# Attention phase: ordering of the start-up constant fills on the Pool engine

A Trainium2 kernel in raw Bass, reviewed for correctness before it was run.

## The reference

~~~python
import numpy as np
import jax
import jax.numpy as jnp
def _softmax(x, axis=-1):
    return jax.nn.softmax(x, axis=axis)
def _gelu(x):
    return jax.nn.gelu(x, approximate=True)
def _silu(x):
    return jax.nn.silu(x)
def _sigmoid(x):
    return jax.nn.sigmoid(x)
def _layernorm(x, axis=-1, eps=1e-05):
    m = jnp.mean(x, axis=axis, keepdims=True)
    v = jnp.var(x, axis=axis, keepdims=True)
    return (x - m) / jnp.sqrt(v + eps)
def _scatter_add(tgt, idx, src, axis=0):
    return tgt.at[idx].add(src)
def _segment_sum(src, seg, n):
    return jax.ops.segment_sum(src, seg, n)
kernel_name = 'mk_decoder_postln_d1_seqx_r4_6032bb'
def setup_inputs(seed: int=0):
    np.random.seed(seed)
    _w = jnp.asarray
    def _rec_inputs():
        import jax
        import jax.numpy as jnp
        _rk = jax.random.key(seed)
        x = -0.000125 + 0.9999 * jax.random.normal(jax.random.fold_in(_rk, 1), (4, 512, 512), jnp.float32)
        _lenS = 512 - jax.random.randint(jax.random.fold_in(_rk, 7), (4,), 0, max(1, 512 // 4) + 1, jnp.int32)
        _lenS2 = 512 - jax.random.randint(jax.random.fold_in(_rk, 8), (4,), 0, max(1, 512 // 4) + 1, jnp.int32)
        itok_BxS_13_99985 = jax.random.randint(jax.random.fold_in(_rk, 11), (4, 512), 13, 99986, jnp.int32)
        _ctx_2048P = jax.random.normal(jax.random.fold_in(_rk, 12), (4, 16, 512), jnp.float32)
        _ctx_2048c = jax.random.dirichlet(jax.random.fold_in(_rk, 512), 0.3 * jnp.ones((16,), jnp.float32), (4, 512))
        _ctx_2048t = jnp.einsum('bsk,bkd->bsd', _ctx_2048c, _ctx_2048P)
        _ctx_2048t = _ctx_2048t * jax.lax.rsqrt(jnp.mean(jnp.square(_ctx_2048t)) + 1e-12) * 0.953939
        ctx_2048 = 6.82029e-06 + 0.0200006 * (_ctx_2048t + 0.3 * jax.random.normal(jax.random.fold_in(_rk, 612), (4, 512, 512), jnp.float32))
        return (x, itok_BxS_13_99985, ctx_2048)
    x, itok_BxS_13_99985, ctx_2048 = _rec_inputs()
    def _L0_attn_setup():
        import jax, jax.numpy as jnp
        import numpy as np
        HEADS = 16
        key = jax.random.key(seed)
        ks = jax.random.split(key, 5)
        B, T, D = (2, 512, 512)
        s = 0.02
        return {'x': jax.random.normal(ks[0], (B, T, D), dtype=jnp.float32), 'Wq': jax.random.normal(ks[1], (D, D), dtype=jnp.float32) * s, 'Wk': jax.random.normal(ks[2], (D, D), dtype=jnp.float32) * s, 'Wv': jax.random.normal(ks[3], (D, D), dtype=jnp.float32) * s, 'Wo': jax.random.normal(ks[4], (D, D), dtype=jnp.float32) * s}
    _L0_attn_all = _L0_attn_setup()
    _L0_attn_in = {k: v for k, v in _L0_attn_all.items() if k in ('Wq', 'Wk', 'Wv', 'Wo')}
    del _L0_attn_all
    def _L0_xattn_setup():
        import jax, jax.numpy as jnp
        import numpy as np
        B, S, D = (4, 1024, 512)
        E = 4
        F = 2048 // E
        VOCAB = 25000
        key = jax.random.key(seed)
        k1, k2, k3, k4, k5 = jax.random.split(key, 5)
        hidden_states = jax.random.normal(k1, (B, S, D), dtype=jnp.float32)
        token_ids = jax.random.randint(k2, (B, S), 0, VOCAB, dtype=jnp.int64)
        Wg = jax.random.normal(k3, (E, F, D), dtype=jnp.float32) * 0.02
        Wu = jax.random.normal(k4, (E, F, D), dtype=jnp.float32) * 0.02
        Wd = jax.random.normal(k5, (E, D, F), dtype=jnp.float32) * 0.02
        return {'hidden_states': hidden_states, 'token_ids': token_ids, 'Wg': Wg, 'Wu': Wu, 'Wd': Wd}
    _L0_xattn_all = _L0_xattn_setup()
    _L0_xattn_in = {k: v for k, v in _L0_xattn_all.items() if k in ()}
    del _L0_xattn_all
    def _L0_ffn_setup():
        import jax, jax.numpy as jnp
        import numpy as np
        def _sparsify_2to4(h):
            B, S, I = h.shape
            g = h.reshape(B, S, I // 4, 4)
            a = jnp.abs(g)
            _, idx = jax.lax.top_k(a, 2)
            pos = jnp.arange(4)
            mask = (pos == idx[..., 0:1]) | (pos == idx[..., 1:2])
            return (g * mask.astype(g.dtype)).reshape(B, S, I)
        key = jax.random.key(seed)
        k1, k2, k3, k4 = jax.random.split(key, 4)
        B, S, H, I = (4, 512, 512, 2048)
        x = jax.random.normal(k1, (B, S, H), dtype=jnp.float32)
        w_gate = jax.random.normal(k2, (H, I), dtype=jnp.float32) / np.sqrt(H)
        w_up = jax.random.normal(k3, (H, I), dtype=jnp.float32) / np.sqrt(H)
        w_down = jax.random.normal(k4, (I, H), dtype=jnp.float32) / np.sqrt(I)
        return {'x': x, 'w_gate': w_gate, 'w_up': w_up, 'w_down': w_down}
    _L0_ffn_all = _L0_ffn_setup()
    _L0_ffn_in = {k: v for k, v in _L0_ffn_all.items() if k in ('w_gate', 'w_up', 'w_down')}
    del _L0_ffn_all
    return {'x': x, 'itok_BxS_13_99985': itok_BxS_13_99985, 'ctx_2048': ctx_2048, 'L0_attn_Wq': _L0_attn_in['Wq'], 'L0_attn_Wk': _L0_attn_in['Wk'], 'L0_attn_Wv': _L0_attn_in['Wv'], 'L0_attn_Wo': _L0_attn_in['Wo'], 'L0_ffn_w_gate': _L0_ffn_in['w_gate'], 'L0_ffn_w_up': _L0_ffn_in['w_up'], 'L0_ffn_w_down': _L0_ffn_in['w_down']}
def reference(x, itok_BxS_13_99985, ctx_2048, L0_attn_Wq, L0_attn_Wk, L0_attn_Wv, L0_attn_Wo, L0_ffn_w_gate, L0_ffn_w_up, L0_ffn_w_down):
    import jax
    import jax.numpy as jnp
    def _L0_attn_ref(x, Wq, Wk, Wv, Wo):
        import jax, jax.numpy as jnp
        import numpy as np
        HEADS = 16
        B, T, _ = x.shape
        H = HEADS
        Dh = Wq.shape[1] // H
        q = (x @ Wq).reshape(B, T, H, Dh)
        k = (x @ Wk).reshape(B, T, H, Dh)
        v = (x @ Wv).reshape(B, T, H, Dh)
        scores = jnp.einsum('bthd,bshd->bhts', q, k)
        mask = jnp.tril(jnp.ones((T, T), dtype=scores.dtype))
        scores = scores * mask
        attn = jax.nn.softmax(scores / T ** 0.5, axis=-1)
        out = jnp.einsum('bhts,bshd->bthd', attn, v).reshape(B, T, H * Dh)
        return out @ Wo
    def _L0_xattn_ref(hidden_states, token_ids, Wg, Wu, Wd):
        import jax, jax.numpy as jnp
        import numpy as np
        B, S, D = (4, 1024, 512)
        E = 4
        F = 2048 // E
        VOCAB = 25000
        tokens_per_expert = VOCAB // E
        tid = jnp.clip(token_ids, 0, VOCAB - 1)
        expert_ids = jnp.minimum(tid // tokens_per_expert, E - 1)
        out = jnp.zeros_like(hidden_states)
        for e in range(E):
            g = jax.nn.silu(jnp.einsum('bsd,fd->bsf', hidden_states, Wg[e]))
            u = jnp.einsum('bsd,fd->bsf', hidden_states, Wu[e])
            y = jnp.einsum('bsf,df->bsd', g * u, Wd[e])
            out = jnp.where((expert_ids == e)[..., None], y, out)
        return out
    def _L0_ffn_ref(x, w_gate, w_up, w_down):
        import jax, jax.numpy as jnp
        import numpy as np
        def _sparsify_2to4(h):
            B, S, I = h.shape
            g = h.reshape(B, S, I // 4, 4)
            a = jnp.abs(g)
            _, idx = jax.lax.top_k(a, 2)
            pos = jnp.arange(4)
            mask = (pos == idx[..., 0:1]) | (pos == idx[..., 1:2])
            return (g * mask.astype(g.dtype)).reshape(B, S, I)
        h = jax.nn.silu(jnp.einsum('bsh,hi->bsi', x, w_gate)) * jnp.einsum('bsh,hi->bsi', x, w_up)
        h_sparse = _sparsify_2to4(h)
        return jnp.einsum('bsi,ih->bsh', h_sparse, w_down)
    x = _layernorm(x + _L0_attn_ref(x, L0_attn_Wq, L0_attn_Wk, L0_attn_Wv, L0_attn_Wo), axis=-1)
    x = _layernorm(x + _L0_xattn_ref(x, itok_BxS_13_99985, ctx_2048, ctx_2048, ctx_2048), axis=-1)
    x = _layernorm(x + _L0_ffn_ref(x, L0_ffn_w_gate, L0_ffn_w_up, L0_ffn_w_down), axis=-1)
    return x
_drawn_inputs = setup_inputs
def setup_inputs(seed=0):
    import zlib
    import numpy as np
    out = dict(_drawn_inputs(seed))
    spreads = {}
    factors = {'L0_attn_Wq': 8.0, 'L0_attn_Wk': 8.0, 'L0_attn_Wv': 3.335, 'L0_attn_Wo': 3.335}
    for name, (base, spread) in spreads.items():
        noise = np.random.default_rng([zlib.crc32(name.encode()), seed]).standard_normal(out[name].shape)
        drawn = base * np.exp(spread * noise) if base else spread * noise
        out[name] = jnp.asarray(drawn.astype(out[name].dtype))
    for name, factor in factors.items():
        out[name] = (out[name] * factor).astype(out[name].dtype)
    return out
~~~

## The kernel before

This version failed with a data race:

~~~text
RaceCondition: Serialization hazard (Pool instruction with Q7 core 6 writing SBUF partitions 96-111 then Pool instruction with Q7 core 0 writing SBUF partitions 96-111): the earlier instruction is Pool instruction #25 and engine Pool is only synchronized with Pool instructions through #13 when the current instruction issues; two Q7 cores both reading, or both writing, the same 16 SBUF partitions at the same time can corrupt data and hang the Pool engine (seen on trn2 hardware). Make the Pool engine wait for the earlier instruction's completion before it issues the current one.
Earlier instruction:
I-121 :  PL Memset out=[dt.float32@m_parts1_set:[[32, 128], [1, 32]]] mode=Const constant=0  update:S[s_const]++1
Current instruction:
I-122 :  PL Memset out=[dt.float32@big_lo_set+790528:[[8192, 2], [1, 1024]]] mode=Const constant=3212836864  update:S[s_const]++1
~~~

Parts that the change does not touch are left out, as marked.

~~~python
from contextlib import ExitStack
import concourse.bass as bass
from concourse import mybir
F32 = mybir.dt.float32
F32R = mybir.dt.float32r
BF16 = mybir.dt.bfloat16
F16 = mybir.dt.float16
I32 = mybir.dt.int32
ALU = mybir.AluOpType
ACT = mybir.ActivationFunctionType
AX = mybir.AxisListType
P = 128
HEADS = 16
EPS = 1e-5
BAR = -1.0e30
def wait_apart(eng, passed, waits):
    for sem, value in waits:
        eng.wait_ge(sem, value)
    eng.sem_inc(passed, 1)
def matmul3(pe, out, a, b, steps, first=0, last=None):
    chain = [(k, i, j) for k in range(steps) for i, j in ((0, 0), (0, 1), (1, 0))]
    last = len(chain) if last is None else last
    for n in range(first, last):
        k, i, j = chain[n]
        ins = pe.matmul(out, a(k, i), b(k, j), start=(n == 0), stop=(n == len(chain) - 1))
    return ins
def attention(nc, w_split, stacks, ident, idx_all, x_t, x_raw, s_xraw, x_rows,
              sorted_rows, route, context, scratch, B, T, D):
    KT = D // P
    NB = T // P
    HD = D // HEADS
    SLOTS = 3
    ROWS = SLOTS * HD
    HPT = P // HD
    NM = D // P
    PAIR = 2
    PPM = HPT // PAIR
    FILLS = 3
    AHEAD = 4
    RING = 4
    scale = 1.0 / float(T) ** 0.5
    wh, wl = w_split
    with ExitStack() as ctx:
        def sb(name, shape, dt):
            return ctx.enter_context(nc.sbuf_tensor(name, shape, dt))
        def sem(name):
            return ctx.enter_context(nc.semaphore(name))
        x_turned = x_raw[:, :].rearrange("p (k t) -> p k t", k=KT)
        x_res = x_raw[:, :].rearrange("p (r d) -> p r d", r=NB)
        x_hl = [sb("x_hi", [P, KT, T], F32R), sb("x_lo", [P, KT, T], F32R)]
        qk_hl = [[sb(f"{n}_{h}", [P, T], F32R) for h in ("hi", "lo")] for n in "qk"]
        stack_all = stacks[:, 0:2 * RING * PAIR * T].rearrange("p (s i h t) -> p s i h t", s=2, i=RING, h=PAIR)
        stack = [[stack_all[:, side, i] for i in range(RING)] for side in range(2)]
        V0, V1, V2, ONE, VW = HD, 2 * HD, 0, 3 * HD, 3 * HD + 2
        v3 = sb("v3", [P, NB, HEADS, VW], BF16)
        v_tail = sb("v_tail", [P, NB, D], F32)
        KEYS = ((0, 0), (1, T), (3, T + (NB - 1) * P), (2, 2 * T))
        PW = 2 * T + 2 * P
        key_at = dict(KEYS)
        probs = [sb(f"probs{i}", [P, PW], F32) for i in range(2)]
        pt_hi = [sb(f"pt_hi{i}", [P, PW], F16) for i in range(3)]
        pt_lo = [sb(f"pt_lo{i}", [P, PW], F16) for i in range(2)]
        o_raw = sb("o_raw", [P, NB, HEADS, HD], F32)
        o_part = [sb(f"o_part{i}", [P, NB, VW], F32) for i in range(2)]
        ot_hl = [[sb(f"ot_{h}{i}", [P, KT, P], F32R) for i in range(2)] for h in ("hi", "lo")]
        minus_one = sb("minus_one", [P, 1], F32)
        ones_bf = sb("ones_bf", [P, P], BF16)
        ident_bf = sb("ident_bf", [P, P], BF16)
        later_bf = sb("later_bf", [P, P], BF16)
        bar_bf = sb("bar_bf", [P, P], BF16)
        left_i = sb("left_i", [P, NB], I32)
        blocks_max = [sb(f"blocks_max{i}", [P, PAIR, NB, NB], F32) for i in range(2)]
        smax = sb("smax", [P, HEADS, NB], F32)
        smax_up = sb("smax_up", [P, HEADS, NB], F32)
        m_parts = [sb(f"m_parts{i}", [P, 32], F32R) for i in range(2)]
        m_rows = [sb(f"m_rows{i}", [P, 32], F32) for i in range(2)]
        rsum = sb("rsum", [P, NB, HEADS], F32)
        c_up = sb("c_up", [P, NB, HEADS], F32)
        n_up = sb("n_up", [P, NB, HEADS], F32)
        den = sb("den", [P, NB, HEADS], F32)
        den2 = sb("den2", [P, NB, HEADS], F32)
        rinv = sb("rinv", [P, NB, HEADS], F32)
        z = [sb(f"z{i}", [P, D], F32) for i in range(NB)]
        o_tmp = [z[i][:, :].rearrange("p (r h d) -> p r h d", r=NB, h=HPT) for i in range(2)]
        v_rest = z[2:4]
        s_sc, s_zeroed = sem("s_sc"), sem("s_zeroed")
        ln = LayerNorm(nc, ctx, "ln1", D)
        bank = [ctx.enter_context(nc.psum_tensor(f"bank{i}", [P, 512], F32)) for i in range(8)]
        S, ST, OB, PJ = bank[0:2], bank[2:5], bank[5:7], bank[7]
        VB, OT, WB = bank[0:4], bank[5:7], (bank[7], bank[0])
        SF = (bank[1], bank[7], bank[6], bank[5])
        SR, OR = len(S), len(OB)
        s_const = sem("s_const")
        s_passed, s_passed_sp = sem("s_passed"), sem("s_passed_sp")
        s_zero = sem("s_zero")
        s_xh = sem("s_xh")
        s_xl = sem("s_xl")
        s_xres = sem("s_xres")
        s_vp = sem("s_vp")
        s_v0 = sem("s_v0")
        s_vr = sem("s_vr")
        s_v1 = sem("s_v1")
        s_v2 = sem("s_v2")
        s_sf = sem("s_sf")
        s_sfe = sem("s_sfe")
        s_pj = sem("s_pj")
        s_pjh = sem("s_pjh")
        s_pjl = sem("s_pjl")
        s_dw = [sem("s_dwq"), sem("s_dwk")]
        s_st = [sem("s_st_even"), sem("s_st_odd")]
        s_S = sem("s_S")
        s_mx = sem("s_mx")
        s_m = sem("s_m")
        s_up = sem("s_up")
        s_mh = sem("s_mhalf")
        s_mt = sem("s_mturned")
        s_mrow = [sem("s_mrow_even"), sem("s_mrow_odd")]
        s_ST = sem("s_ST")
        s_e = sem("s_e")
        s_hi = sem("s_hi")
        s_lo = sem("s_lo")
        s_pv = sem("s_pv")
        s_oe = sem("s_oe")
        s_os = [sem("s_os_pool"), sem("s_os_dve")]
        s_c = sem("s_c")
        s_t = [sem("s_t_pool"), sem("s_t_dve")]
        s_on = [sem("s_on_pool"), sem("s_on_dve")]
        s_ot = sem("s_ot")
        s_oth = sem("s_oth")
        s_otl = sem("s_otl")
        s_wo = sem("s_wo")
        s_z = sem("s_z")
        s_x1 = sem("s_x1")
        NG = 2 * NM
        G_AHEAD = 6
        NH = B * HEADS
        starts = {6: 0, 7: 3, 8: 10, 9: 13, 10: 16, 11: 19, 12: 22, 13: 25}
        pieces = {}
        for g, at in starts.items():
            pieces[at], pieces[at + 1] = (g, 0, 6), (g, 6, 12)
        split_at = {at + 2: g for g, at in starts.items()}
        x_split_at = {6: 0, 7: 1, 8: 2, 9: 3}
        between = [("v", 0), ("turn", 0), ("turn", 1), ("v", 2), ("out", 0), ("turn", 2), ("first", 0), ("out", 1),
                   ("turn", 3), ("out", 2), ("out", 3), ("sums", 0)]
        ALONE = HEADS - 1
        def runs(more, p):
            return p in pieces and (more or pieces[p][0] < NG)
        def splits(more, p):
            return p in split_at and (more or split_at[p] < NG)
        def sum_parts(eng, side, b, c):
            part = [o_part[c % 2][:, :, i:i + HD] for i in (V0, V1, V2)]
            n = 3 * (b if side else b * ALONE + c)
            eng.wait_ge(s_oe, b * HEADS + c + 1)
            eng.tensor_tensor(part[1], part[1], part[2], ALU.add).then_inc(s_os[side], 1)
            eng.tensor_copy(rsum[:, :, c:c + 1], o_part[c % 2][:, :, ONE:ONE + 1]).then_inc(s_os[side], 1)
            eng.wait_ge(s_os[side], PRIMED + n + 1)
            eng.tensor_tensor(o_raw[:, :, c, :], part[0], part[1], ALU.add).then_inc(s_os[side], 1)
        def norm_heads(eng, side, b, m):
            per_batch = (NM - 1, 1)[side]
            n = (b * per_batch + (m if side == 0 else 0)) * 5
            hs = slice(m * HPT, (m + 1) * HPT)
            count = [0]
            def link(ins):
                count[0] += 1
                ins.then_inc(s_t[side], 1)
                eng.wait_ge(s_t[side], n + count[0])
            eng.wait_ge(s_c, b * NM + m + 1)
            if b > 0:
                eng.wait_ge(s_sc, b * NB * 16)
            else:
                eng.wait_ge(s_zeroed, 1)
            tail = v_tail[:, :, m * P:(m + 1) * P].rearrange("p r (h d) -> p r h d", h=HPT)
            above = c_up[:, :, hs].unsqueeze(3).broadcast_to([P, NB, HPT, HD])
            link(eng.tensor_tensor(den[:, :, hs], c_up[:, :, hs], n_up[:, :, hs], ALU.mult))
            if side == 1:
                link(eng.tensor_tensor(o_tmp[side], tail, above, ALU.mult))
                sum_parts(eng, side, b, HEADS - 1)
                eng.wait_ge(s_os[1], PRIMED + 3 * (b + 1))
            eng.wait_ge(s_os[0], PRIMED + 3 * (b * ALONE + min((m + 1) * HPT, ALONE)))
            link(eng.tensor_tensor(den2[:, :, hs], den[:, :, hs], rsum[:, :, hs], ALU.add))
            if side == 0:
                link(eng.tensor_tensor(rinv[:, :, hs], den2[:, :, hs],
                                       minus_one[:, :].unsqueeze(2).broadcast_to([P, NB, HPT]), ALU.pow))
                link(eng.tensor_tensor(o_tmp[side], tail, above, ALU.mult))
            else:
                link(eng.reciprocal(rinv[:, :, hs], den2[:, :, hs]))
            link(eng.tensor_tensor(o_raw[:, :, hs, :], o_raw[:, :, hs, :], o_tmp[side], ALU.add))
            ins = eng.tensor_tensor(o_raw[:, :, hs, :], o_raw[:, :, hs, :],
                                    rinv[:, :, hs].unsqueeze(3).broadcast_to([P, NB, HPT, HD]), ALU.mult)
            ins.then_inc(s_on[side], 1)
        counts = [OT[i][:, 0:route.E * route.NT] for i in range(2)]
        PRIMED = 1
        block = ctx.enter_context(nc.Block())
        @block.gpsimd
        def _(pool):
            pool.sem_inc(s_os[0], PRIMED)
            pool.sem_inc(s_os[1], PRIMED)
            pool.memset(z[0][:, :], 0.0).then_inc(s_const, 1)
            ln.start(pool)
            route.start(pool)
            pool.memset(ones_bf[:, :], 1.0).then_inc(s_const, 1)
            pool.memset(v3[:, :, :, ONE:ONE + 1], 1.0).then_inc(s_const, 1)
            pool.memset(minus_one[:, :], -1.0).then_inc(s_const, 1)
            pool.memset(ident_bf[:, :], 0.0).then_inc(s_const, 1)
            pool.memset(later_bf[:, :], 1.0).then_inc(s_const, 1)
            pool.memset(bar_bf[:, :], 0.0).then_inc(s_const, 1)
            pool.iota(left_i[:, :], [[-P, NB]], base=T - 1, channel_multiplier=-1).then_inc(s_const, 1)
            for i in range(2):
                pool.memset(blocks_max[i][:, :, :, :], 0.0).then_inc(s_const, 1)
                pool.memset(m_parts[i][:, :].bitcast(F32), 0.0).then_inc(s_const, 1)
            for i in range(RING):
                pool.memset(stack[1][i][ROWS:ROWS + 2, :, :].bitcast(F32), -1.0).then_inc(s_const, 1)
            pool.wait_ge(s_const, 12 + RING)
            pool.affine_select(out=ident_bf[:, :], in_=ident_bf[:, :], compare_op=ALU.not_equal, fill=1.0, base=0,
                               pattern=[[-1, P]], channel_multiplier=1).then_inc(s_const, 1)
            pool.affine_select(out=later_bf[:, :], in_=later_bf[:, :], compare_op=ALU.is_gt, fill=0.0, base=0,
                               pattern=[[-1, P]], channel_multiplier=1).then_inc(s_const, 1)
            pool.affine_select(out=bar_bf[:, :], in_=bar_bf[:, :], compare_op=ALU.is_ge, fill=BAR, base=0,
                               pattern=[[1, P]], channel_multiplier=-1).then_inc(s_const, 1)
            pool.tensor_copy(n_up[:, :, :], left_i[:, :].unsqueeze(2).broadcast_to([P, NB, HEADS])).then_inc(s_const, 1)
            pool.wait_ge(s_zero, 16)
            pool.sem_inc(s_zeroed, 1)
            pool.wait_ge(route.s_idx_all, 1)
            for b in range(B):
                for m in range(NM):
                    for c in range(m * HPT, min((m + 1) * HPT, ALONE)):
                        sum_parts(pool, 0, b, c)
                    if m < NM - 1:
                        norm_heads(pool, 0, b, m)
                for n in range(NB + 1):
                    if n < NB:
                        ln.rstd(pool, b * NB + n, n)
                    if n > 0:
                        r = n - 1
                        wait_apart(pool, ln.s_passed[1], [(s_x1, b * NB + r + 1)])
                        pool.indirect_dma_start(sorted_rows, bass.IndirectOffsetOnAxis(idx_all[:, b * NB + r:b * NB + r + 1], 0),
                                                z[r][:, :], None).then_inc(s_sc, 16)
            pool.wait_ge(s_sc, B * NB * 16)
        NCONST = 16 + RING
        @block.sync
        def _(sp):
            def put(b, m):
                gm = b * NM + m
                for side in range(2):
                    g = gm * 2 + side
                    for half, done in enumerate((s_pjh, s_pjl)):
                        sp.wait_ge(done, g + 1)
                        sp.dma_start(scratch[side][half][m], qk_hl[side][half][:, :].bitcast(F32)).then_inc(s_dw[side], 16)
            def stack_up(b, i):
                m, gi = i // PPM, b * NM * PPM + i
                gm = b * NM + m
                if i % PPM == 0:
                    wait_apart(sp, s_passed_sp, [(s_dw[side], (gm + 1) * 32) for side in range(2)])
                if gi >= RING:
                    sp.wait_ge(s_ST, FILLS * PAIR * (gi - RING + 1))
                for side, order in enumerate(((0, 0, 1), (0, 1, 0))):
                    for slot, half in enumerate(order):
                        src = scratch[side][half][m].rearrange("(h r) t -> r h t", r=HD)
                        at = i % PPM * PAIR
                        sp.dma_start(stack[side][gi % RING][slot * HD:(slot + 1) * HD, :, :].bitcast(F32),
                                     src[:, at:at + PAIR, :]).then_inc(s_st[gi % 2], 16)
            def max_rows(gi):
                wait_apart(sp, s_passed_sp, [(s_mt, gi + 1)])
                for part in range(2):
                    to = stack[0][gi % RING][ROWS + part:ROWS + part + 1, :, :].rearrange(
                        "p h (r i n) -> p (h r) i n", r=NB, n=32)
                    for i in range(P // 32):
                        at = 32 * i + part * PAIR * NB
                        sp.dma_start(to[:, :, i, :].bitcast(F32),
                                     m_rows[gi % 2][at:at + PAIR * NB, :]).then_inc(s_mrow[gi % 2], 16)
            PPB = NM * PPM
            def batch(b, more):
                n = b * PPB
                if more:
                    wait_apart(sp, s_passed_sp, [(s_xl, (b + 1) * KT)])
                    sp.wait_ge(s_z, PRIMED + b * NB)
                    sp.dma_start(x_turned, x_t[b + 1]).then_inc(s_xraw, 16)
                else:
                    sp.wait_ge(s_z, PRIMED + b * NB)
                    sp.dma_start(x_res, x_rows[b]).then_inc(s_xres, 16)
                for i in range(PPB):
                    if i + 4 < PPB:
                        stack_up(b, i + 4)
                    elif more:
                        stack_up(b + 1, i + 4 - PPB)
                    if i == 1:
                        put(b, NM - 1)
                    if i == 3 and more:
                        sp.wait_ge(s_xl, (b + 2) * KT)
                        sp.dma_start(x_res, x_rows[b]).then_inc(s_xres, 16)
                        put(b + 1, 0)
                    if i in (5, 6) and more:
                        put(b + 1, i - 4)
                    if i + 2 < PPB or more:
                        max_rows(n + i + 2)
            route.load(sp)
            for m in range(2):
                put(0, m)
                stack_up(0, 2 * m)
                stack_up(0, 2 * m + 1)
            max_rows(0)
            sp.wait_ge(s_const, NCONST)
            tiles = sorted_rows.rearrange("(t p) d -> p t d", p=P)
            zeros = z[0][:, :].unsqueeze(1).broadcast_to([P, sorted_rows.shape[0] // P, D])
            sp.dma_start(tiles, zeros).then_inc(s_zero, 16)
            max_rows(1)
            put(0, 2)
            for b in range(B):
                batch(b, b < B - 1)
        @block.tensor
        def _(pe):
            def project(b, g, first, last):
                m, side = g // 2 % NM, g % 2
                if first == 0:
                    pe.wait_ge(s_xl, (b + 1 + g // (2 * NM)) * KT)
                    pe.wait_ge(s_pjl, b * 2 * NM + g)
                ins = matmul3(pe, PJ[:, :], lambda k, i: (wh, wl)[i][side][:, k, m * P:(m + 1) * P],
                              lambda k, j: x_hl[j][:, k, :], KT, first, last)
                if last == 3 * KT:
                    ins.then_inc(s_pj, 1)
            def scores(C, fill):
                gi, h = C // PAIR, C % PAIR
                if fill == 0:
                    pe.wait_ge(s_st[gi % 2], 6 * 16 * (gi // 2 + 1))
                n = FILLS * C + fill
                if n >= SR:
                    pe.wait_ge(s_mx, n - SR + 1)
                to, at = S[n % SR], 0
                q, k = stack[0][gi % RING], stack[1][gi % RING]
                for r in ((0, 1), (2,), (3,))[fill]:
                    w = (r + 1) * P
                    pe.matmul(to[:, at:at + w], q[0:ROWS, h, r * P:w], k[0:ROWS, h, 0:w], start=True, stop=False)
                    ins = pe.matmul(to[:, at + r * P:at + w], bar_bf[:, :], ident_bf[:, :], start=False, stop=True)
                    at += w
                ins.then_inc(s_S, 1)
            def turned_scores(C):
                gi, h = C // PAIR, C % PAIR
                pe.wait_ge(s_mrow[gi % 2], 8 * 16 * (gi // 2 + 1))
                q, k = stack[0][gi % RING], stack[1][gi % RING]
                for fill, keys in enumerate(((0,), (1, 3), (2,))):
                    if C > 0:
                        pe.wait_ge(s_e, FILLS * (C - 1) + fill + 1)
                    for j in keys:
                        w = T - j * P
                        at = key_at[j] - fill * T
                        pe.matmul(ST[fill][:, at:at + w], k[0:ROWS + 2, h, j * P:(j + 1) * P],
                                  q[0:ROWS + 2, h, j * P:T], start=True, stop=False)
                        ins = pe.matmul(ST[fill][:, at:at + P], ident_bf[:, :], bar_bf[:, :], start=False, stop=True)
                    ins.then_inc(s_ST, 1)
            def values(C):
                c = C % HEADS
                if C >= OR:
                    pe.wait_ge(s_oe, C - OR + 1)
                pe.wait_ge(s_lo, C + 1)
                for r in range(NB):
                    out = OB[C % OR][:, r * VW:(r + 1) * VW]
                    chain = [(j, half, at) for j in range(r + 1) for half, at in ((0, V2), (1, V0))]
                    for n, (j, half, at) in enumerate(chain):
                        first = key_at[j] + (r - j) * P
                        p = (pt_hi[C % 3], pt_lo[C % 2])[half][:, first:first + P]
                        ins = pe.matmul(out[:, at:ONE + 1], p, v3[:, j, c, at:ONE + 1],
                                        start=(n == 0), stop=(n == len(chain) - 1))
                ins.then_inc(s_pv, 1)
            def v_product(j):
                matmul3(pe, VB[j][:, :], lambda k, i: x_hl[i][:, k, j * P:(j + 1) * P],
                        lambda k, i: (wh, wl)[i][2][:, k, :], KT).then_inc(s_vp, 1)
            def v_sums(b):
                pe.wait_ge(s_v2, (b + 1) * NB)
                for r in reversed(range(NB)):
                    chain = [(j, part) for j in range(r, NB) for part in (V0, V1, V2)]
                    for n, (j, part) in enumerate(chain):
                        ins = pe.matmul(SF[r][:, :], (later_bf if j == r else ones_bf)[:, :],
                                        v3[:, j, :, part:part + HD], start=(n == 0), stop=(n == len(chain) - 1))
                    ins.then_inc(s_sf, 1)
            def turn_heads(b, r):
                if r == 0:
                    pe.wait_ge(s_on[0], (b + 1) * (NM - 1))
                    pe.wait_ge(s_on[1], b + 1)
                if r >= 2:
                    pe.wait_ge(s_otl, b * NB + r - 1)
                for k in range(KT):
                    ins = pe.transpose(OT[r % 2][:, k * P:(k + 1) * P],
                                       o_raw[:, r, k * HPT:(k + 1) * HPT, :].rearrange("p h d -> p (h d)"),
                                       ident[:, :])
                ins.then_inc(s_ot, 1)
            def out_product(b, r):
                pe.wait_ge(s_otl, b * NB + r + 1)
                if r >= 2:
                    pe.wait_ge(s_z, PRIMED + b * NB + r - 1)
                matmul3(pe, WB[r % 2][:, :], lambda k, i: ot_hl[i][r % 2][:, k, :],
                        lambda k, i: (wh, wl)[i][3][:, k, :], KT).then_inc(s_wo, 1)
            def batch(b, more):
                for c in range(HEADS):
                    C = b * HEADS + c
                    ahead = more or c + AHEAD < HEADS
                    if c < HEADS - 1:
                        turned_scores(C + 1)
                    if c == 0:
                        pe.wait_ge(s_sfe, (b + 1) * NB)
                        pe.wait_ge(s_z, PRIMED + b * NB)
                    if ahead:
                        scores(C + AHEAD, 0)
                        scores(C + AHEAD, 1)
                    if runs(more, 2 * c):
                        project(b, *pieces[2 * c])
                    if ahead:
                        scores(C + AHEAD, 2)
                    if runs(more, 2 * c + 1):
                        project(b, *pieces[2 * c + 1])
                    values(C)
                for step, r in between:
# ... lines 412 to 425 left out
            for g in range(4):
                project(0, g, 0, 3 * KT)
                v_product(g)
                if g == 1:
                    pe.wait_ge(s_const, NCONST)
                    route.count(pe, ones_bf[:, :], counts[0], counts[1])
            pe.wait_ge(s_pjl, 4)
# ... lines 433 to 443 left out
        def _(act):
# ... lines 445 to 499 left out
            def batch(b, more):
                for c in range(HEADS):
                    C = b * HEADS + c
# ... lines 503 to 554 left out
        def _(dve):
# ... lines 556 to 571 left out
            def row_maxima(gi):
# ... lines 573 to 575 left out
                U = PAIR * NB
# ... lines 577 to 632 left out
            def batch(b, more):
                places = route.places(dve) if not more else None
                for c in range(HEADS):
                    C = b * HEADS + c
# ... lines 637 to 667 left out
            for g in range(4):
                split_proj(0, g)
                v_split(0, (g,))
                next(routing, None)
            dve.wait_ge(s_const, NCONST)
            for C in range(AHEAD):
                maxima(C)
# ... lines 675 to 679 left out
class LayerNorm:
    def __init__(self, nc, ctx, name, D, ring=4):
        self.D = D
        sb = lambda n, shape: ctx.enter_context(nc.sbuf_tensor(f"{name}_{n}", shape, F32))
# ... lines 684 to 688 left out
        self.s_half = ctx.enter_context(nc.semaphore(f"{name}_s_half"))
        self.s_passed = [ctx.enter_context(nc.semaphore(f"{name}_s_passed{i}")) for i in range(2)]
        self.s_st = ctx.enter_context(nc.semaphore(f"{name}_s_stats"))
        self.s_mv = ctx.enter_context(nc.semaphore(f"{name}_s_mv"))
        self.s_ve = ctx.enter_context(nc.semaphore(f"{name}_s_ve"))
        self.s_r = ctx.enter_context(nc.semaphore(f"{name}_s_r"))
# ... lines 695 to 722 left out
class Route:
    def __init__(self, nc, ctx, tok_src, idx_all, tile_expert, slot_idx, place_idx, N, E, VOCAB):
        NT = N // P
        NS = NT + E - 1
# ... lines 727 to 729 left out
        def sb(name, shape, dt=F32):
            return ctx.enter_context(nc.sbuf_tensor(name, shape, dt))
# ... lines 732 to 762 left out
        self.s_place = ctx.enter_context(nc.semaphore("s_place"))
        self.s_tok, self.s_c, self.s_v, self.s_m = [ctx.enter_context(nc.semaphore(n))
                                                    for n in ("s_tok", "s_rc", "s_rv", "s_rm")]
        self.N_ONEHOT = 3 + 2 * E + 1
        self.s_idx_all = ctx.enter_context(nc.semaphore("s_idx_all"))
# ... lines 768 to 782 left out
    def chain(self, dve, inside, tiles):
        E, NT = self.E, self.NT
# ... lines 785 to 888 left out
def prepare(nc, w_dram, w_split, ident, x_src, x_turned, s_xraw, D):
    KT = D // P
    wh, wl = w_split
    n_w = len(w_dram)
    with ExitStack() as ctx:
        raw = [ctx.enter_context(nc.sbuf_tensor(f"w_raw{i}", [P, KT, D], F32)) for i in range(n_w)]
        s_w = [ctx.enter_context(nc.semaphore(f"s_w{i}")) for i in range(n_w)]
        s_id = ctx.enter_context(nc.semaphore("s_id"))
        s_wh = ctx.enter_context(nc.semaphore("s_wh"))
# ... lines 898 to 919 left out
class ContextHalves:
    def __init__(self, nc, ctx, src, raw, hi, lo):
        self.src, self.raw, self.hi, self.lo = src, raw, hi, lo
        self.s_in = [ctx.enter_context(nc.semaphore(f"s_ctx{e}")) for e in range(len(raw))]
        self.s_hi = ctx.enter_context(nc.semaphore("s_mh"))
        self.s_lo = ctx.enter_context(nc.semaphore("s_ml"))
# ... lines 926 to 933 left out
class FfnWeights:
    RING = 4
    def __init__(self, nc, ctx, D, J):
        KT = D // P
        self.raw = [ctx.enter_context(nc.sbuf_tensor(f"fw_raw{i}", [P, D], F32)) for i in range(self.RING)]
        self.gate_up = [[ctx.enter_context(nc.sbuf_tensor(f"{n}_{h}", [P, J, KT, P], F32R)) for h in ("hi", "lo")]
                        for n in ("wg", "wu")]
        self.s_raw = [ctx.enter_context(nc.semaphore(f"s_fraw{i}")) for i in range(self.RING)]
        self.s_hi = ctx.enter_context(nc.semaphore("s_ph"))
        self.s_lo = ctx.enter_context(nc.semaphore("s_pl"))
# ... lines 944 to 955 left out
def late(nc, big, x2, context, ident, tile_expert, slot_idx, place_idx, sorted_rows, ordered_rows, order_dram, weights,
         gate, up, down, out_rows, N, E, D, I):
    KT = D // P
    NS = N // P + E - 1
    RING = weights.RING
    RR = 4
    J = 4
    TW = 512
    RW = TW // P
    CH = J * P
    NCH = I // CH
    NR = N // TW
    NT = N // P
    GUP, DP = 2 * J, J
    PIECES = GUP + DP
    LINKS = 11
    EARLY = NS - 8
    TURN = NS - RW
# ... lines 974 to 977 left out
    with ExitStack() as ctx:
        def sb(name, shape, dt=F32, at=ctx):
            return at.enter_context(nc.sbuf_tensor(name, shape, dt))
        def sem(name):
            return ctx.enter_context(nc.semaphore(name))
# ... lines 983 to 1005 left out
        bank = [ctx.enter_context(nc.psum_tensor(f"f_bank{i}", [P, 512], F32)) for i in range(8)]
        XB, EU, EG, EY = bank[0:2], bank[2:4], bank[4:6], bank[6:8]
        GB, UB, YB = bank[0:2], bank[2:4], bank[4:8]
# ... lines 1009 to 1489 left out
def build(nc, x, x_t, tok, ctx_t, wq, wk, wv, wo, gate, up, down, out):
    B, T, D = x.shape
    N = B * T
    E = ctx_t.shape[0]
    I = down.shape[0]
    VOCAB = 25000
    KT = D // P
    NB = T // P
    NS = N // P + E - 1
    def scratch(name, shape):
        return nc.dram_tensor(name, shape, F32, kind="Internal").ap()
# ... lines 1501 to 1503 left out
    order_dram = nc.dram_tensor("order_dram", [N, 1], I32, kind="Internal").ap()
    with ExitStack() as ctx:
        def sb(name, shape, dt):
            return ctx.enter_context(nc.sbuf_tensor(name, shape, dt))
        def sem(name):
            return ctx.enter_context(nc.semaphore(name))
# ... lines 1510 to 1516 left out
        with nc.sbuf_tensor("w_qk", [P, 4, KT, D], F32R) as w_qk_tile:
# ... lines 1518 to 1523 left out
        with ExitStack() as actx:
            x_raw = actx.enter_context(nc.sbuf_tensor("x_raw", [P, KT * T], F32))
# ... lines 1526 to 1538 left out
def kernel(x, itok_BxS_13_99985, ctx_2048, L0_attn_Wq, L0_attn_Wk, L0_attn_Wv, L0_attn_Wo, L0_ffn_w_gate,
# ... lines 1540 to 1562 left out
    aps = [nc.dram_tensor(n, a.shape, mybir.dt.from_np(a.dtype), kind="ExternalInput").ap()
           for n, a in arrays.items()]
    out = nc.dram_tensor("out", x.shape, F32, kind="ExternalOutput").ap()
# ... lines 1566 to 1569 left out
~~~

## The change

The Pool engine prepares the constants of the attention phase: identity and mask matrices, zeroed statistics tiles, and the rows of -1 under the stacked keys. The -1 rows lie at partitions 96 and 97 of the stack ring, so the Q7 core that fills them is not the one that fills those partitions in a full-height memset. The revised start-up makes Pool wait until its earlier constant fills have completed before it fills these rows. The rest of the sequence and its semaphore totals stay as they were.

~~~diff
--- before.py
+++ after.py
@@ -207,8 +207,9 @@
             pool.iota(left_i[:, :], [[-P, NB]], base=T - 1, channel_multiplier=-1).then_inc(s_const, 1)
             for i in range(2):
                 pool.memset(blocks_max[i][:, :, :, :], 0.0).then_inc(s_const, 1)
                 pool.memset(m_parts[i][:, :].bitcast(F32), 0.0).then_inc(s_const, 1)
+            pool.wait_ge(s_const, 12)
             for i in range(RING):
                 pool.memset(stack[1][i][ROWS:ROWS + 2, :, :].bitcast(F32), -1.0).then_inc(s_const, 1)
             pool.wait_ge(s_const, 12 + RING)
             pool.affine_select(out=ident_bf[:, :], in_=ident_bf[:, :], compare_op=ALU.not_equal, fill=1.0, base=0,
~~~

## The check

The check is the build for the chip, then a run in the instruction-level simulator with its race detector on. The run must end, and the outputs must be finite and agree with the reference within bounds. The ways it can end:

A. it passes
B. a data race: two accesses to the same memory (SBUF, PSUM or DRAM) that nothing orders, a PSUM bank conflict among them
C. a semaphore race: a wait that different increments can meet, or an increment or clear that is not ordered with a wait and can change what the wait sees
D. deadlock or hang: instructions wait on each other for ever, whether the build finds the cycle, the simulator stops, or the run times out
E. NaN or inf turns up in an output or on the way
F. wrong values: finite, but they differ from the reference by more than the check allows
G. a read of memory that was never written or still holds another tile's data, or an access out of bounds
H. the build refuses the kernel: no space, an operand or instruction that the hardware rules do not allow, or a check of the builder such as low-precision accumulation
I. the chip stops the program with an error

## The review, before the run

**The reported hazard.** The tool message pairs the memset of `m_parts[1]` over 128 partitions, where core 6 writes partitions 96-111, with `pool.memset(stack[1][i][ROWS:ROWS + 2, :, :]...)`. There `ROWS` = 3*32 = 96. The second instruction starts at partition 96 with two channels, so core 0 does the writing. The tensors differ, but the 16-partition group is shared. The Trainium skill's GPSIMD reference says consecutive Pool instructions do not hold the cores to each other, and it advises a wait on the producer's completion semaphore between them. A Pool wait on `s_const` is the right kind of fix.

**Count at the new wait.** Increments of `s_const` in program order:
- `z[0]` gives 1.
- `ones_bf`, `v3`, `minus_one`, `ident_bf`, `later_bf` and `bar_bf` bring it to 7.
- The iota on `left_i` brings it to 8.
- Two trips of `blocks_max` and `m_parts` bring it to 12.

`pool.wait_ge(s_const, 12)` therefore needs all twelve, including I-121, the last. A smaller number would have left I-121 open, and a larger one would hang.

`ln.start(pool)` and `route.start(pool)` are not handed `s_const`, so they cannot fill the count. Nothing after the wait can have incremented it yet, so no other set of increments can meet it.

**Fills on other semaphores.** Pool was synchronized through #13 and I-121 is #25. The eleven `s_const` fills from `ones_bf` on account for #15-#25, so #14 probably belongs to `route.start`. It is covered too. An instruction completes only when all eight cores are done and each core runs in order, so completion of #25 implies completion of #14.

**The four ring memsets among themselves.** All start at partition 96 with two partitions, so core 0 does every one. Their columns are disjoint: `i` selects a separate `PAIR * T` = 1024-element range, matching `[1, 1024]` in the message. No second core enters.

**After the ring.** `pool.wait_ge(s_const, 12 + RING)` is 16 and joins the four memsets before the full-height `affine_select` calls. Core 6 cannot return to 96-111 while core 0 is writing. Three selects and the `n_up` copy reach 20, and `NCONST = 16 + RING` is 20. SP, PE and DVE waits on `NCONST` keep their meaning.

**Deadlock.** The new wait depends only on Pool instructions already issued. The following `pool.wait_ge(s_zero, 16)` depends on SP, whose zero-fill DMA waits for `NCONST`. Pool reaches that total before blocking on `s_zero`, so no cycle forms.

**Other writers of the stack.** `stack_up` writes rows 0-95. `max_rows` writes rows 96-97 of `stack[0]` only, while the fill is in `stack[1]`. The flat offset agrees: 790528 = 96*8192 + 4096, and 4096 is the start of side 1. PE reads `k[0:ROWS + 2]` in `turned_scores`; PE waits for `NCONST` at `g == 1` of its start-up loop, ahead of the per-head work.

**Later Pool work in the attention block.** `sum_parts` and `norm_heads` use all 128 partitions, so each core stays on its own group.
- `sum_parts` increments three times per head, and `PRIMED + n + 1` waits for the first of them.
- `norm_heads` has five links on each side, matching `* 5`.
- Side 0 handles 15 heads, matching `ALONE`.
- `o_tmp` uses `z[0]` only after `s_zeroed` in batch 0, or after the scatter count later.

**Numerics, shapes, space.** The wait changes no operand, allocation or value.

**Least trust.** The bodies of `ln.rstd`, `Route` and `late` are not shown, and the earlier run stopped in the start-up code. Another Pool instruction with a nonzero start partition there could raise the same complaint. In the visible Pool code of the attention block, the ring memset is the only fill that starts off partition 0.

Chances: A 0.80, B 0.09, C 0.02, D 0.02, E 0.01, F 0.03, G 0.01, H 0.01, I 0.01.
Forecast: A

## The result

The version failed with a semaphore race.

~~~text
SemaphoreRace: SP (I-1058) increments semaphore 148:s_st_odd from 576 to 592 and is not ordered after PE (I-2870)'s wait for it >= 576, which can be met by SP (I-1017) (incremented it to 496), SP (I-1018) (incremented it to 512), SP (I-1019) (incremented it to 528), SP (I-1020) (incremented it to 544), SP (I-1021) (incremented it to 560), SP (I-1022) (incremented it to 576) and also by SP (I-1018) (incremented it to 512), SP (I-1019) (incremented it to 528), SP (I-1020) (incremented it to 544), SP (I-1021) (incremented it to 560), SP (I-1022) (incremented it to 576) and this update: on hardware the wait may pass after either.
~~~

## The repair

A later version passed the same check. Against the failing version:

~~~diff
--- before.py
+++ after.py
@@ -101,19 +101,19 @@
         s_vr = sem("s_vr")
         s_v1 = sem("s_v1")
         s_v2 = sem("s_v2")
         s_sf = sem("s_sf")
         s_sfe = sem("s_sfe")
         s_pj = sem("s_pj")
         s_pjh = sem("s_pjh")
         s_pjl = sem("s_pjl")
         s_dw = [sem("s_dwq"), sem("s_dwk")]
-        s_st = [sem("s_st_even"), sem("s_st_odd")]
+        s_st = [sem(f"s_st{i}") for i in range(RING)]
         s_S = sem("s_S")
         s_mx = sem("s_mx")
         s_m = sem("s_m")
         s_up = sem("s_up")
         s_mh = sem("s_mhalf")
         s_mt = sem("s_mturned")
         s_mrow = [sem("s_mrow_even"), sem("s_mrow_odd")]
         s_ST = sem("s_ST")
         s_e = sem("s_e")
@@ -253,19 +253,19 @@
                 if i % PPM == 0:
                     wait_apart(sp, s_passed_sp, [(s_dw[side], (gm + 1) * 32) for side in range(2)])
                 if gi >= RING:
                     sp.wait_ge(s_ST, FILLS * PAIR * (gi - RING + 1))
                 for side, order in enumerate(((0, 0, 1), (0, 1, 0))):
                     for slot, half in enumerate(order):
                         src = scratch[side][half][m].rearrange("(h r) t -> r h t", r=HD)
                         at = i % PPM * PAIR
                         sp.dma_start(stack[side][gi % RING][slot * HD:(slot + 1) * HD, :, :].bitcast(F32),
-                                     src[:, at:at + PAIR, :]).then_inc(s_st[gi % 2], 16)
+                                     src[:, at:at + PAIR, :]).then_inc(s_st[gi % RING], 16)
             def max_rows(gi):
                 wait_apart(sp, s_passed_sp, [(s_mt, gi + 1)])
                 for part in range(2):
                     to = stack[0][gi % RING][ROWS + part:ROWS + part + 1, :, :].rearrange(
                         "p h (r i n) -> p (h r) i n", r=NB, n=32)
                     for i in range(P // 32):
                         at = 32 * i + part * PAIR * NB
                         sp.dma_start(to[:, :, i, :].bitcast(F32),
                                      m_rows[gi % 2][at:at + PAIR * NB, :]).then_inc(s_mrow[gi % 2], 16)
@@ -316,19 +316,19 @@
                     pe.wait_ge(s_xl, (b + 1 + g // (2 * NM)) * KT)
                     pe.wait_ge(s_pjl, b * 2 * NM + g)
                 ins = matmul3(pe, PJ[:, :], lambda k, i: (wh, wl)[i][side][:, k, m * P:(m + 1) * P],
                               lambda k, j: x_hl[j][:, k, :], KT, first, last)
                 if last == 3 * KT:
                     ins.then_inc(s_pj, 1)
             def scores(C, fill):
                 gi, h = C // PAIR, C % PAIR
                 if fill == 0:
-                    pe.wait_ge(s_st[gi % 2], 6 * 16 * (gi // 2 + 1))
+                    pe.wait_ge(s_st[gi % RING], 2 * SLOTS * 16 * (gi // RING + 1))
                 n = FILLS * C + fill
                 if n >= SR:
                     pe.wait_ge(s_mx, n - SR + 1)
                 to, at = S[n % SR], 0
                 q, k = stack[0][gi % RING], stack[1][gi % RING]
                 for r in ((0, 1), (2,), (3,))[fill]:
                     w = (r + 1) * P
                     pe.matmul(to[:, at:at + w], q[0:ROWS, h, r * P:w], k[0:ROWS, h, 0:w], start=True, stop=False)
                     ins = pe.matmul(to[:, at + r * P:at + w], bar_bf[:, :], ident_bf[:, :], start=False, stop=True)
~~~

## Which parts matter

Each of these was run through the same check:

- only the part of the repair at lines 110 to 110 (from `s_st = [sem("s_st_even"), sem("s_st_odd")]`) of the failing version: failed with a semaphore race ("SemaphoreRace: SP (I-1058) increments semaphore 148:s_st1 from 576 to 592 and is not ordered after PE (I-2870)'s wait for it >= 576, which can be met by SP (I-1017) (incremented it to 496), SP (I-1018) (incremented it to 512), SP (I-1019) (incremented it to 528), SP (I-1020) (incremented it to 544), SP (I-1021) (incremented it to 560), SP (I-1022) (incremented it to 576) and also by SP (I-1018) (incremented it to 512), SP (I-1019) (incremented it to 528), SP (I-1020) (incremented it to 544), SP (I-1021) (incremented it to 560), SP (I-1022) (incremented i")
- only the part of the repair at lines 262 to 262 (from `src[:, at:at + PAIR, :]).then_inc(s_st[gi % 2], 16)`) of the failing version: was refused by the build ("IndexError: list index out of range /   line 1533, in build: attention(nc, w_split, big[1], ident, idx_all, x_t, x_raw, s_xraw, /   line 241, in attention: @block.sync")
- only the part of the repair at lines 325 to 325 (from `pe.wait_ge(s_st[gi % 2], 6 * 16 * (gi // 2 + 1))`) of the failing version: was refused by the build ("IndexError: list index out of range /   line 311, in attention: @block.tensor /   line 443, in _: batch(b, b < B - 1)")
- the repair without its part at lines 110 to 110 (from `s_st = [sem("s_st_even"), sem("s_st_odd")]`) of the failing version: was refused by the build ("IndexError: list index out of range /   line 1533, in build: attention(nc, w_split, big[1], ident, idx_all, x_t, x_raw, s_xraw, /   line 241, in attention: @block.sync")
- the repair without its part at lines 262 to 262 (from `src[:, at:at + PAIR, :]).then_inc(s_st[gi % 2], 16)`) of the failing version: deadlocked ("DeadlockException: Deadlock detected! / simulate(): machine quiescent with 31 timeline(s) still parked — deadlock: /   core 0 I-140: parked on SemWait { wait: SyncWait { sync_type: semaphore, id: 164, ant_name: Some("s_oe"), wait_mode: sem_ge_imm, wait_value: Some(1), wait_reg: None }, receive_overhead_ns: 35 }")
- the repair without its part at lines 325 to 325 (from `pe.wait_ge(s_st[gi % 2], 6 * 16 * (gi // 2 + 1))`) of the failing version: deadlocked ("DeadlockException: Deadlock detected! / simulate(): machine quiescent with 25 timeline(s) still parked — deadlock: /   core 0 I-174: parked on SemWait { wait: SyncWait { sync_type: semaphore, id: 164, ant_name: Some("s_oe"), wait_mode: sem_ge_imm, wait_value: Some(5), wait_reg: None }, receive_overhead_ns: 35 }")

## Why

**The fault is in the fill counting for the stack ring. The change did not touch those lines.** The stack has `RING` = 4 slots, but its fills are counted on two semaphores:

- SP: `.then_inc(s_st[gi % 2], 16)`, six DMAs per pair, so 96 per pair.
- PE: `pe.wait_ge(s_st[gi % 2], 6 * 16 * (gi // 2 + 1))` in `scores`, at fill 0.

Pair `gi + 2` therefore adds to the semaphore on which PE waits for pair `gi`. Nothing printed makes SP hold back until PE has passed that wait.

**Arithmetic of the message.** Pairs 1, 3, 5, 7 and 9 bring `s_st_odd` to 480. Pair 11 takes it from 480 to 576, which are the six updates I-1017 to I-1022. The wait for 576 is 6 * 16 * (11 // 2 + 1), so it belongs to pair 11; it stands at `scores(22, 0)` and again at `scores(23, 0)`. I-1058, from 576 to 592, is the first DMA of pair 13.

**What gates pair 13.** The line is `sp.wait_ge(s_ST, FILLS * PAIR * (gi - RING + 1))`, which is 3 * 2 * 10 = 60. That count is reached when `turned_scores(19)` ends. In PE code order, the step with C = 18 runs `turned_scores(C + 1)`, which is 19, and then `scores(C + AHEAD, 0)`, which is 22. So `s_ST` can reach 60 before PE has passed its wait for pair 11. The gate protects slot 1 from overwriting, because slot 1 last held pair 9. It says nothing about the pair 11 wait.

If one DMA of pair 11 is late, its other five and one of pair 13 also make 576. That is the second set in the message: I-1018 to I-1022 "and this update".

The earlier version stopped at a start-up memset. This version got past that hazard and reached code that had been wrong all along.

**The repair.** It gives each slot its own semaphore. Pair 11 now waits on `s_st[3]` for 288, and the next pair to raise that semaphore is 15. Pair 15 waits for `s_ST` at 72, the end of `turned_scores(23)`. In PE code that lies at C = 22, after `scores(22, 0)` at C = 18 and `scores(23, 0)` at C = 19. Every later increment is thus ordered after the wait, so this cures the fault rather than quieting the checker. Writing `2 * SLOTS` for 6 changes no value.

**All three parts are needed:**

- Line 110 alone still races, on `s_st1`, since only two of the four semaphores are used.
- Line 262 alone, line 325 alone, and the repair without 110 index past a list of two.
- Without 262, `s_st[2]` and `s_st[3]` are never raised. PE at C = 0 reaches `scores(4, 0)`, pair 2, before `values(0)`. It stops there, and `s_oe` never reaches 1, the value in the message.
- Without 325, pair 4 at `scores(8, 0)` wants 288 on `s_st[0]`, which every fourth pair from 0 raises by 96, so the count needs pairs 0, 4 and 8. SP's pair 8 first needs `s_ST` at 30, the end of `turned_scores(9)`, which PE runs after that wait. PE stops at C = 4 before `values(4)`, and `s_oe` stays below 5, as printed.

**Not settled.** The same gate relation holds for earlier pairs, for example 3 and 5. Why the tool spoke first at 11 and 13 is not shown. Other synchronization, some of it in left-out lines, may have ordered the earlier ones.

## On a chip

It can do harm: PE could pass its wait while one DMA of pair 11 has not landed, and score with rows left in slot 3 by pair 7, giving wrong numbers without an error. The Trainium skill's DMA page reports this on trn2: with two DMAs in flight on one semaphore, the later one's completions filled the count and stale data was read. That page and the code support it for this pattern; no chip run of this kernel is shown, and the late DMA it needs may be rare here.

## The review in hindsight

The work on `s_const` held: the count of 12 was right and the Pool hazard did not return. The miss was in "Other writers of the stack". It says "`stack_up` writes rows 0-95" and moves on after comparing row ranges. What orders those DMAs with PE's reads was never asked, and `s_st` does not appear in the review at all.

Both sides were printed: `.then_inc(s_st[gi % 2], 16)` in `stack_up` and the wait in `scores`. Two semaphores over four slots was the sign. Taking one pair, its successor of the same parity, the `s_ST` gate, and the order of `turned_scores(C + 1)` before `scores(C + AHEAD, 0)` would have shown the gap.

"Least trust" noted that "the earlier run stopped in the start-up code", but then looked only for another hazard of the same Pool kind, chiefly in bodies not shown. Everything after the start-up was equally untested by that run, and much of it was visible. The review's argument about which increments can meet a wait covered `s_const` and was not made for `s_st`.

## What to carry to other kernels

When a fix moves a run past an early failure, the code behind it has not been checked by that run; review its semaphores as if they were new. For a ring filled by DMA, compare the number of semaphores with the number of slots. Then, for each wait on these semaphores, find the next increment of the same semaphore and the line that holds it back until the wait has passed or the DMAs that the wait counts have landed. A gate that protects a slot from being overwritten need not protect a count shared with another slot.
